# A change to a kernel

A Trainium2 kernel in Tile for eight cores. Each change is traced through the code before it is run; then its result is given, and at the end why.

## The inputs

From the reference program:

~~~python
kernel_name = 'mk_early_fusion_d1_tok_img768_r4_27a20b'
~~~

The reference program's inputs, by name, type and shape, before any split over the cores:

~~~text
x: bfloat16 [16, 3, 112, 112]
txt: bfloat16 [16, 128, 192]
L0_tok_W: bfloat16 [768, 192]
L0_tok_b: bfloat16 [192]
L0_tok_cls_token: bfloat16 [1, 1, 192]
L0_attn_w_qkv: bfloat16 [576, 192]
L0_attn_b_qkv: bfloat16 [576]
L0_attn_w_out: bfloat16 [192, 192]
L0_attn_b_out: bfloat16 [192]
L0_ffn_router_w: bfloat16 [8, 192]
L0_ffn_probe_w: bfloat16 [24, 192]
L0_ffn_router_emb: bfloat16 [8, 24]
L0_ffn_fatigue: bfloat16 [8]
L0_ffn_energy: bfloat16 [8]
L0_ffn_w_fast1: bfloat16 [8, 192, 768]
L0_ffn_w_slow1: bfloat16 [8, 192, 768]
L0_ffn_h_fast1: bfloat16 [8, 192, 768]
L0_ffn_m_gate1: bfloat16 [8]
L0_ffn_b1: bfloat16 [8, 768]
L0_ffn_w_fast2: bfloat16 [8, 768, 192]
L0_ffn_w_slow2: bfloat16 [8, 768, 192]
L0_ffn_h_fast2: bfloat16 [8, 768, 192]
L0_ffn_m_gate2: bfloat16 [8]
L0_ffn_b2: bfloat16 [8, 192]
~~~

## The kernel

This version passes the check below. Parts that the changes do not touch are left out, as marked.

~~~python
from concourse import bass, mybir
from concourse.libnrt import PhysicalAddress
from concourse.masks import make_identity
from concourse.replica_groups import get_dma_mask_from_physical, logical_to_physical_core_id
F32 = mybir.dt.float32
BF = mybir.dt.bfloat16
FH = mybir.dt.float16
U32 = mybir.dt.uint32
I32 = mybir.dt.int32
ET = mybir.EngineType
AF = mybir.ActivationFunctionType
ALU = mybir.AluOpType
AX = mybir.AxisListType
ALL = ("core_a", "core_b", "hbm")
GROUPS = [list(range(8))]
E_DIM = 192
NH = 12
# ... lines 18 to 25 left out
def kernel(tc, ins, outs):
    nc = tc.nc
    out = outs[0]
    V, S, P, T, SY = nc.vector, nc.scalar, nc.gpsimd, nc.tensor, nc.sync
    g = lambda n: ins["L0_ffn_" + n]
    KP = lambda a: 96 + a
    seg = lambda ap: ap.rearrange("p (s c) -> p s c", c=206)[:, :, 0:178]
    with (
        tc.sbuf_pool(name="sb", bufs=1) as sb,
        tc.sbuf_pool(name="hp", bufs=1) as hp,
    ):
        def ld(eng, shape, src, name):
            t = sb.tile(shape, BF, name=name)
            eng.dma_start(out=t[:], in_=src)
            return t
        tile = lambda shape, dt, name: sb.tile(shape, dt, name=name)
        xs = tile([48, 157, 16], BF, "xs")
# ... lines 43 to 49 stand in the diff
        wf1, hf1, ws1 = [tile([97, 2, 768], BF, n) for n in ("wf1", "hf1", "ws1")]
        wf2, hf2, ws2 = [tile([128, 6, E_DIM], BF, n) for n in ("wf2", "hf2", "ws2")]
        rw = tile([8, E_DIM], BF, "rw")
        pw = tile([24, E_DIM], BF, "pw")
        emb = tile([8, 24], BF, "emb")
        b2 = tile([8, E_DIM], BF, "b2")
        mg = tile([128, 2], BF, "mg")
        mg32 = tile([128, 2], F32, "mg32")
        ident = tile([128, 128], FH, "ident")
        identb = tile([128, 128], BF, "identb")
        indp = tile([1, 128], BF, "indp")
        indc = tile([1, 128], BF, "indc")
        nhalf = tile([128, 3], F32, "nhalf")
        w1m = tile([128, 2, 768], BF, "w1m")
        w2m = tile([128, 6, E_DIM], BF, "w2m")
# ... lines 65 to 71 stand in the diff
        qa = tile([128, 3, 384], FH, "qa")
        wqT = tile([97, 2, 2, NH, 32], FH, "wqT")
        wvT = tile([97, 2, E_DIM], FH, "wvT")
        woT = tile([97, 2, E_DIM], FH, "woT")
# ... lines 76 to 86 stand in the diff
        tri = tile([128, 128], BF, "tri")
        x2b = tile([128, 3, 256], BF, "x2b")
        ysb2 = [tile([128, 2, 512], BF, f"yb{i}") for i in range(2)]
# ... lines 90 to 96 stand in the diff
        def loads():
            V.memset(xs[:, 0:1, :], 0.0)
            V.memset(xs[:, 50:79, :], 0.0)
            for s in range(2):
                ld(P, h0t[64 * s : 64 * s + 64, :, :], ins["txt"].rearrange("i (p s) e -> s p i e", s=2)[s])
            ld(S, wtok[:], ins["L0_tok_W"].rearrange("(p x) e -> p x e", p=48))
            for c in range(3):
                for i in range(2):
                    ld((SY, P if c == 2 else S)[i], xw[16 * c : 16 * c + 16, i],
                       ins["x"][i, c, :, :].rearrange("(hp py) w -> py hp w", py=16))
            ld(SY, wqkv[:], ins["L0_attn_w_qkv"].rearrange("(p t) e -> p t e", t=8))
            ld(SY, brow[96:97, 0:576], ins["L0_attn_b_qkv"][:].unsqueeze(0))
            for t, n in ((wf1, "w_fast1"), (hf1, "h_fast1"), (ws1, "w_slow1")):
                ld(SY, t[0:96, :, :], g(n)[0, :, :].rearrange("(p a) f -> p a f", a=2))
# ... lines 111 to 118 stand in the diff
            ld(SY, b2[:], g("b2")[:, :])
            ld(SY, brow[96:97, 768:776], g("energy")[:].unsqueeze(0))
            ld(SY, brow[96:97, 776:784], g("fatigue")[:].unsqueeze(0))
        def constants():
            make_identity(nc, ident[:])
            ld(P, tokb[:], ins["L0_tok_b"][:].unsqueeze(0))
            ld(P, clsv[:], ins["L0_tok_cls_token"][0, :, :])
            for i in range(2):
                ld(P, mg[:, i : i + 1], g(f"m_gate{i + 1}")[:].unsqueeze(0).to_broadcast([128, 1]))
            P.memset(nhalf[:], -0.5)
            P.memset(indp[:], 0.0)
            P.memset(indp[:, 1:50], 1.0)
            P.memset(indp[:, 79:128], 1.0)
            P.memset(indc[:], 0.0)
            P.memset(indc[:, 0:1], 1.0)
            P.memset(indc[:, 78:79], 1.0)
            P.memset(ones[:], 1.0)
            V.memset(msp[:], 0.0)
            V.tensor_copy(identb[:], ident[:])
            V.memset(wqT[:], 0.0)
            V.memset(wqT[96:97, 1, 1, :, 16:17], 1.0)
            V.memset(xT[96:97, :, :], 1.0)
            V.memset(kT[:, :, 178:206], 0.0)
            V.memset(qT[:, :, 178:206], 0.0)
        def constants2():
            P.memset(vT[:, :, :, 16:17], 1.0)
# ... lines 145 to 152 stand in the diff
            P.memset(w1m[96:128, 1, :], 0.0)
            P.memset(t1[96:97, 1, :], 0.0)
            P.affine_select(out=tri[:], in_=ones[:], compare_op=ALU.is_ge, fill=0.0, base=0, pattern=[[1, 128]], channel_multiplier=-1)
        t1 = tile([97, 2, 768], BF, "t1")
        t2 = tile([128, 6, E_DIM], BF, "t2")
        fl = lambda t: t.rearrange("p m c -> p (m c)")
        def scale2():
            S.activation(fl(t2[:]), fl(ws2[:]), AF.Copy, scale=mg32[:, 1:2])
        def add1():
            V.tensor_tensor(out=fl(wf1[0:96]), in0=fl(wf1[0:96]), in1=fl(hf1[0:96]), op=ALU.add)
        def scale1():
            V.tensor_scalar(out=fl(t1[0:96]), in0=fl(ws1[0:96]), scalar1=mg32[0:96, 0:1], scalar2=None, op0=ALU.mult)
        def merge1(a):
            src = lambda t: t[0 : 96 + a, a, :].rearrange("p (k m) -> p m k", m=6)
            P.tensor_tensor(out=w1m[0 : 96 + a, a, :].rearrange("p (m k) -> p m k", m=6), in0=src(t1), in1=src(wf1), op=ALU.add)
        def add2():
            P.tensor_tensor(out=fl(wf2[:]), in0=fl(wf2[:]), in1=fl(hf2[:]), op=ALU.add)
        def spread():
            with tc.collective(replica_groups=GROUPS, shared_outs=[w1all[:], w2all[:]], sems=2) as cc:
                s1, s2 = cc.sems
                def cast(dst, src, sem):
                    return cc.remote_dma_broadcast_einops(
                        dst[:].rearrange("p r a f -> p r (a f)"), fl(src[:]), remote_sem=sem, repeat="R p f -> S p R f")
                i1 = cast(w1all, w1m, s1)
                late_memsets()
                P.tensor_tensor(out=fl(w2m[:]), in0=fl(wf2[:]), in1=fl(t2[:]), op=ALU.add)
                i2 = cast(w2all, w2m, s2)
                cc.wait_inc(s1, i1, acquire=[w1all[:]])
                cc.wait_inc(s2, i2, acquire=[w2all[:]])
        def late_memsets():
            P.memset(x2b[:, :, 96:128], 0.0)
            P.memset(x2b[:, :, 224:256], 0.0)
            P.memset(x2b[:, :, 224:225], 1.0)
# ... lines 186 to 194 stand in the diff
            st = hp.tile([128, 6], F32, name=f"st{name}")
            V.bn_stats(out=st[:], in_=src)
            mv = hp.tile([128, 2], F32, name=f"mv{name}")
            V.bn_aggr(out=mv[:], in_=st[:])
            ve = hp.tile([128, 1], F32, name=f"ve{name}")
            V.tensor_scalar(out=ve[:], in0=mv[:, 1:2], scalar1=1e-5, scalar2=None, op0=ALU.add)
            rs = hp.tile([128, 1], F32, name=f"rs{name}")
            P.tensor_tensor(out=rs[:], in0=ve[:], in1=nhalf[:, 0:1], op=ALU.pow)
            return mv, rs
        def ln_norm(src, st, name):
            xn = hp.tile([128, E_DIM], FH, name=f"xn{name}")
            V.tensor_scalar(out=xn[:], in0=src, scalar1=st[0][:, 0:1], scalar2=st[1][:], op0=ALU.subtract, op1=ALU.mult)
            return xn
        with tc.psum_pool(name="psB", bufs=3) as psB:
            sct = lambda dt=F32, shape=None: psB.tile(shape or [128, 4, 256], dt, name="sc")
            po1 = psB.tile([128, 512], F32, name="po1", bufs=1)
            po02 = psB.tile([128, 2, 256], F32, name="po02", bufs=1)
            pe = po1[:, 0:E_DIM]
            def untranspose(pt, xn):
                for a in range(2):
                    T.transpose(pt[:, a, :], xn[:, 96 * a : 96 * a + 96], ident[:])
            with tc.manual_schedule(engines={ET.PE, ET.DVE, ET.Activation, ET.Pool, ET.SP}):
                loads()
                constants()
                for i in range(10):
                    T.matmul(po02[:].rearrange("p a f -> p (a f)"), lhsT=msp[:, 0, 0, :, :].rearrange("p j d -> p (j d)"),
                             rhs=msp[:].rearrange("p t g j d -> p (t g j d)")[:, 0:512], start=True, stop=True)
                sa = [ln_stats(h0[t], f"a{t}") for t in (0, 2)]
                xn0 = ln_norm(h0[0], sa[0], "a0")
                xn2 = ln_norm(h0[2], sa[1], "a2")
                for x in range(16):
                    T.matmul(pe, lhsT=xs[:, 0:128, x], rhs=wtok[:, x, :], start=(x == 0), stop=False)
                T.matmul(pe, lhsT=indp[:], rhs=tokb[:], start=False, stop=False)
# ... lines 228 to 233 stand in the diff
                T.matmul(pval, lhsT=indp[:], rhs=ones[0:1, 0:1], start=True, stop=False)
                T.matmul(pval, lhsT=indc[:], rhs=ones[0:1, 0:1], start=False, stop=True)
                pt0 = sct(FH, [96, 2, 128])
                untranspose(pt0, xn0)
                V.tensor_copy(xT[0:96, :, 0:128], pt0[:])
                pt2 = sct(FH, [96, 2, 128])
                untranspose(pt2, xn2)
                S.copy(xT[0:96, :, 256:384], pt2[:])
                pwq = sct(BF, [96, 2, 1024])
                for a in range(2):
                    for t in range(8):
                        T.transpose(pwq[:, a, 72 * t : 72 * t + 72], wqkv[:, t, 96 * a : 96 * a + 96], identb[0:72, 0:72])
# ... lines 246 to 248 left out
                for a in range(2):
                    S.mul(wdst(a, 0), wsrch(a, 0), 0.25)
                S.mul(wqT[96:97, 1, 0, :, 0:16], brow[96:97, 0:192].rearrange("p (h d) -> p h d", h=NH), 0.25)
                xn1 = ln_norm(h0p[:], s1, "a1")
# ... lines 253 to 255 left out
                V.tensor_copy(wqT[96:97, 1, 1, :, 0:16], brow[96:97, 192:384].rearrange("p (h d) -> p h d", h=NH))
                pt1 = sct(FH, [96, 2, 128])
                untranspose(pt1, xn1)
                S.copy(xT[0:96, :, 128:256], pt1[:])
                padv = hp.tile([128, 1], F32, name="padv")
                V.tensor_scalar(out=padv[:], in0=pval, scalar1=99.0, scalar2=-99.0, op0=ALU.mult, op1=ALU.add)
                V.tensor_scalar(out=iot[:, 1, :], in0=iot[:, 1, :], scalar1=padv[:], scalar2=None, op0=ALU.add)
                def project(gq):
                    for qk in (1, 0):
                        pp = sct(F32, [128, 1024])
                        for a in range(2):
                            T.matmul(pp[:, 0:356], lhsT=wqT[0 : KP(a), a, qk, 4 * gq : 4 * gq + 4, :], rhs=seg(xT[0 : KP(a), a, :]), start=(a == 0), stop=(a == 1))
                        (V.tensor_copy if gq == 2 or gq + qk == 0 else S.copy)(seg((qT, kT)[qk][:, gq, :]), pp[:, 0:356].rearrange("p (s c) -> p s c", s=2))
                def values():
                    pv = sct()
                    for t in range(3):
                        for a in range(2):
                            T.matmul(pv[:, t, 0:192], lhsT=xT[0 : KP(a), a, 128 * t : 128 * t + 128], rhs=wvT[0 : KP(a), a, :], start=(a == 0), stop=(a == 1))
                    pvv = pv[:, :, 0:192].rearrange("p t (h d) -> p t h d", h=NH)
                    V.tensor_copy(vT[:, :, :, 0:16], pvv[:, 0:3:2])
                    V.tensor_copy(vP[0:50, 0, :, 0:16], pvv[0:50, 1])
                    V.tensor_copy(vP[64:128, 1, :, 0:16], pvv[64:128, 1])
                    V.memset(vP[64:78, 1, :, :], 0.0)
                def scores(ps, kind, gq, jp, lhs, rhs, w):
                    for i in range(2):
                        for jj in range(2):
                            j = 2 * jp + jj
                            if kind == "T":
                                c0, m, off, slot = 256 * i, 128, 0, i
                            else:
                                c0, m, off, slot = 128 + 64 * i, 64, 64 * i, 0
                            T.matmul(ps[off : off + m, 2 * jj + slot, 0:178],
                                     lhsT=lhs[32 * j : 32 * j + 32, gq, c0 : c0 + m],
                                     rhs=rhs[32 * j : 32 * j + 32, gq, 206 * i : 206 * i + 178],
                                     start=True, stop=True, tile_position=(32 * j, off))
                def maxes(gq, kind, jp):
                    ps = sct()
                    scores(ps, kind, gq, jp, qT, kT, 0)
                    js = slice(2 * jp, 2 * jp + 2)
                    pv = ps[:].rearrange("p (j t) c -> p j t c", j=2)
                    if kind == "T":
                        V.tensor_reduce(out=msp[:, 0::2, gq, js, 16].rearrange("p t j -> p j t"), in_=pv[:, :, :, 0:178], axis=AX.X, op=ALU.max, negate=True)
                    else:
                        V.tensor_reduce(out=msp[:, 1, gq, js, 16], in_=pv[:, :, 0, 0:178], axis=AX.X, op=ALU.max, negate=True)
                def fold(gq):
                    pm = sct(F32, [128, 1024])
                    T.matmul(pm[:, 0:384], lhsT=ident[:], rhs=qT[:, gq, 0:384], start=True, stop=False)
                    for t in range(3):
                        T.matmul(pm[:, 128 * t : 128 * t + 128], lhsT=msp[:, t, gq, :, :].rearrange("p j d -> p (j d)"), rhs=ident[:], start=False, stop=(t == 2))
                    S.copy(qa[:, gq, :], pm[:, 0:384])
                def exps(gq, kind, jp):
                    ps = sct()
                    scores(ps, kind, gq, jp, kT, qa, 1)
# ... lines 309 to 339 stand in the diff
                merge1(0)
                merge1(1)
                for a in range(2):
                    S.copy(wvT[0:96, a, :].rearrange("e (p t) -> e p t", t=8), wsrc(a, 2).rearrange("e t p -> e p t"))
                S.copy(wvT[96:97, 1, :], brow[96:97, 384:576])
                for n, u in enumerate(units):
                    maxes(0, *u)
                    if n == 0:
                        project(1)
# ... lines 349 to 354 stand in the diff
                        maxes(gq + 1, *u)
                        if n == 0:
                            fold(gq)
                        else:
                            exps(gq, *units[n - 1])
                        if gq == 0 and n == 1:
                            project(2)
# ... lines 362 to 483 stand in the diff
                iob = iot[:].unsqueeze(2).to_broadcast([128, 3, 2, 8])
# ... lines 485 to 490 stand in the diff
                for t in range(3):
                    for j in range(2):
                        T.matmul(ptot, lhsT=ones[:], rhs=mm[:, t, j, :, :], start=(t + j == 0), stop=(t + j == 3))
                for t in range(3):
                    seq = [(tri, t, j) for j in range(2)] + [(ones, u, j) for u in range(t) for j in range(2)]
                    for n, (w, u, j) in enumerate(seq):
                        T.matmul(prk[:, t, :], lhsT=w[:], rhs=mm[:, u, j, 0, :], start=(n == 0), stop=(n == len(seq) - 1))
                cnt = hp.tile([1, 16], I32, name="cnt")
                msum = hp.tile([128, 3, 8], F32, name="msum")
                V.tensor_tensor(out=msum[:], in0=mm[:, :, 0, 0, :], in1=mm[:, :, 1, 0, :], op=ALU.add)
                V.tensor_scalar(out=cnt[:, 0:8], in0=ptot[0:1, 0, :], scalar1=1.0, scalar2=None, op0=ALU.max)
                V.tensor_copy(cnt[:, 8:16], ptot[0:1, 1, :])
                rk = sb.tile([128, 3, 8], F32, name="rk")
                V.tensor_tensor(out=rk[:], in0=prk, in1=msum[:], op=ALU.mult)
                offs = sb.tile([128, 1, 8], F32, name="offs")
# ... lines 506 to 508 left out
        gs = [sb.tile([128, 3, NMAX], BF, name=f"gs{i}") for i in range(3)]
        xg = [sb.tile([128, 2, 512], BF, name=f"xg{i}") for i in range(3)]
        hr = [sb.tile([128, 2, 512], BF, name=f"hr{i}") for i in range(3)]
        hx = [sb.tile([128, 6, 512], BF, name=f"hx{i}") for i in range(2)]
        gp = sb.tile([128, 3, 2, 768], FH, name="gp")
        gpa = sb.tile([128, 3, 768], FH, name="gpa")
        gpT = sb.tile([128, 6, 384], FH, name="gpT")
        with tc.psum_pool(name="psD", bufs=4) as psD:
# ... lines 517 to 520 left out
            def gather(e):
                px = psD.tile([128, 2, 512], F32, name="pp")
                for a in range(2):
                    for t in range(3):
                        T.matmul(sh(px[:, a, 0:NMAX], T, e), lhsT=x2b[:, t, 128 * a : 128 * a + 128], rhs=sh(gs[e % 3][:, t, :], T, e), start=(t == 0), stop=(t == 2))
                S.activation(sh(xg[e % 3][:, :, 0:NMAX], S, e), sh(px[:, :, 0:NMAX], S, e), AF.Copy)
            def fc1(e, mps):
                for mp in mps:
# ... lines 529 to 534 left out
                    if e < 5 and mp > 0:
                        S.activation(sh(r[:, :, 0:NMAX], S, e), sh(ph[:, :, 0:NMAX], S, e), AF.Relu)
                    else:
                        V.tensor_scalar(out=sh(r[:, :, 0:NMAX], V, e), in0=sh(ph[:, :, 0:NMAX], V, e), scalar1=0.0, scalar2=None, op0=ALU.max)
                    S.activation(sh(hx[e % 2][:, 2 * mp : 2 * mp + 2, 0:NMAX], S, e), sh(r[:, :, 0:NMAX], S, e), AF.Square)
            def fc2(e):
# ... lines 541 to 544 left out
                if e < 4:
                    S.activation(sh(ysb2[e % 2][:, :, 0:NMAX], S, e), sh(py[:, :, 0:NMAX], S, e), AF.Copy)
                else:
                    V.tensor_scalar(out=sh(ysb2[e % 2][:, :, 0:NMAX], V, e), in0=sh(py[:, :, 0:NMAX], V, e), scalar1=1.0, scalar2=None, op0=ALU.mult)
                (V if e == 7 else P).tensor_copy(ysort[:, :, bass.ds(orr[e], NMAX)], ysb2[e % 2][:, :, 0:NMAX])
            def scat(k):
                pt = psD.tile([128, 2, 1024], FH, name="pp")
                for t in range(3):
                    T.transpose(pt[:, 0, 128 * t : 128 * t + 128], gpa[:, t, 128 * k : 128 * k + 128], ident[:])
                S.copy(gpT[:, k, :], pt[:, 0, 0:384])
# ... lines 555 to 558 left out
            slot = sb.tile([128, 3, 2], F32, name="slot")
            g12 = sb.tile([128, 3, 2, 1], F32, name="g12")
            gT = sb.tile([8, 3, 128], BF, name="gT")
            def slots():
                rko = hp.tile([128, 3, 1, 8], F32, name="rko")
                V.tensor_tensor(out=rko[:, :, 0, :], in0=rk[:], in1=offs[:].to_broadcast([128, 3, 8]), op=ALU.add)
                rks = hp.tile([128, 3, 2, 8], F32, name="rks")
                V.tensor_tensor(out=rks[:], in0=mm[:, :, :, 0, :], in1=rko[:].to_broadcast([128, 3, 2, 8]), op=ALU.mult)
                d = hp.tile([128, 3, 1], F32, name="d")
                V.tensor_tensor(out=d[:], in0=mx[:, :, 1:2], in1=mx[:, :, 0:1], op=ALU.subtract)
                V.tensor_reduce(out=slot[:], in_=rks[:], axis=AX.X, op=ALU.add)
                ex = hp.tile([128, 3, 1], F32, name="ex")
                S.activation(ex[:], d[:], AF.Exp)
                return ex
            def gating(ex):
                d = hp.tile([128, 3, 1], F32, name="d1")
                V.tensor_scalar(out=d[:], in0=ex[:], scalar1=1.0, scalar2=None, op0=ALU.add)
                V.reciprocal(out=g12[:, :, 0, :], in_=d[:])
                V.tensor_tensor(out=g12[:, :, 1, :], in0=g12[:, :, 0, :], in1=ex[:], op=ALU.mult)
            def bias_gates():
                gm = hp.tile([128, 3, 2, 8], F32, name="gm")
                V.tensor_tensor(out=gm[:], in0=mm[:, :, :, 0, :], in1=g12[:].to_broadcast([128, 3, 2, 8]), op=ALU.mult)
                gb = hp.tile([128, 3, 8], BF, name="gb")
                V.tensor_tensor(out=gb[:], in0=gm[:, :, 0, :], in1=gm[:, :, 1, :], op=ALU.add)
                return gb
            def bias_transpose(gb):
                pg = psD.tile([8, 3, 128], BF, name="pp")
                for t in range(3):
                    T.transpose(pg[:, t, :], gb[:, t, :], identb[:])
                S.copy(gT[:], pg[:])
            def weights(t):
                for j in range(2):
                    V.tensor_scalar(out=gp[:, t, j, :], in0=iotf[:], scalar1=slot[:, t, j : j + 1], scalar2=g12[:, t, j, :], op0=ALU.is_equal, op1=ALU.mult)
                P.tensor_tensor(out=gpa[:, t, :], in0=gp[:, t, 0, :], in1=gp[:, t, 1, :], op=ALU.add)
            with tc.manual_schedule(engines={ET.PE, ET.DVE, ET.Activation}):
                load_counts(ET.PE, T, [])
                load_counts(ET.Activation, S, [(512, 2)])
# ... lines 596 to 624 left out
            yk = sb.tile([128, 6, E_DIM], BF, name="yk")
            pa = [psD.tile([128, 2, 512], F32, name="pp") for i in range(2)]
            po = [pa[0][:, 0, 0:192], pa[0][:, 1, 0:192], pa[1][:, 0, 0:192]]
            with tc.manual_schedule(engines={ET.PE, ET.DVE, ET.Activation}):
                for t in range(3):
                    T.matmul(po[t], lhsT=gT[:, t, :], rhs=b2[:], start=True, stop=False)
                def untr(k2):
                    pt = psD.tile([128, 2, 1024], BF, name="pp")
                    for j in range(2):
                        ks = slice(128 * (2 * k2 + j), 128 * (2 * k2 + j) + 128)
                        T.transpose(pt[:, 0, 192 * j : 192 * j + 128], ysort[:, 0, ks], identb[:])
                        T.transpose(pt[:, 0, 192 * j + 128 : 192 * j + 192], ysort[64:128, 1, ks], identb[64:128, 64:128])
                    (V.tensor_copy if k2 == 1 else S.copy)(yk[:, 2 * k2 : 2 * k2 + 2, :], pt[:, 0, 0:384])
                def accum(k):
                    for t in (1, 0, 2):
                        T.matmul(po[t], lhsT=gpT[:, k, 128 * t : 128 * t + 128], rhs=yk[:, k, :], start=False, stop=(k == 5))
# ... lines 641 to 647 left out
                ysb = [sb.tile([128, E_DIM], BF, name=f"ysb{t}") for t in range(3)]
                for t in (1, 0, 2):
                    V.tensor_tensor(out=ysb[t][:], in0=po[t], in1=acc[:, t, :], op=ALU.add)
        with tc.collective(replica_groups=GROUPS, shared_outs=[evp[:], evt[:]], sems=3) as cc:
            ov = out.rearrange("(r i) n c -> i n r c", i=2)
            of = out.rearrange("(r i) n c -> i r (n c)", i=2)
            for arm in tc.SwitchCoreId([ET.Pool, ET.SP, ET.Activation], n=128):
# ... lines 655 to 662 left out
                if rank == 0:
                    total = sum(get_dma_mask_from_physical(phys[r], phys[0]).bit_count() for r in range(8))
                    cc.wait_inc(cc.sems[0], total, acquire=[evp[:]])
                    SY.dma_start(out=ov[0, 0:50], in_=evp[0:50, :, :])
                    S.dma_start(out=ov[1, 0:50], in_=evp[78:128, :, :])
                    for i, eng in ((0, SY), (1, S)):
                        cc.wait_inc(cc.sems[1 + i], 2 * total, acquire=[evt[64 * i : 64 * i + 64]])
                        eng.dma_start(out=of[i, :, 50 * E_DIM : 178 * E_DIM].rearrange("r (p f) -> p r f", f=2 * E_DIM),
                                      in_=evt[64 * i : 64 * i + 64, :, :, :].rearrange("p r s c -> p r (s c)"))
~~~

## The check

Each version is built for the chip and then run in the instruction-level simulator with its race detector on. The run must end, and the outputs must be finite and agree with the reference within bounds. A version can fail by a data race, a semaphore race, a deadlock, NaN or inf, wrong values, a read of memory that it has not written, or a refusal by the build. The simulator fills memory that was never written with NaN and refuses most reads of bytes that still belong to an earlier tile. Tile gives a tile its slot at its first write; tiles of one tag take their slots in the order in which the code first writes them, while other ready work may be reordered; a deadlock over slots is found when the kernel is built. The race detector takes semaphore waits and drains, with what follows from them, as order. Queue order serves between TensorE's matmuls and transposes, except in the row-tile case below; on another engine it does not order a compute instruction's write after an earlier compute instruction's read, whatever the distance. It also counts as data races, when nothing orders them, two engines on one PSUM bank and 32-partition quadrant, reads included; two matmuls from different row tiles of one tiling mode into one bank and quadrant; and two Pool instructions in which different Q7 cores both read or both write the same 16 partitions, the cores being counted from each operand's start partition. A wait on an engine's compute instruction covers its earlier compute instructions. Most reads of SBUF or PSUM bytes last written under another tensor's name are refused, padding included.

## Change 1, to the kernel above

~~~diff
--- before.py
+++ after.py
@@ -43,7 +43,7 @@
         h0t = tile([128, 2, E_DIM], BF, "h0t")
         wtok = tile([48, 16, E_DIM], BF, "wtok")
         wqkv = tile([72, 8, E_DIM], BF, "wqkv")
-        wout = tile([96, 2, E_DIM], BF, "wout")
+        wout = tile([96, 2, E_DIM + 1], BF, "wout")
         tokb = tile([1, E_DIM], BF, "tokb")
         clsv = tile([1, E_DIM], BF, "clsv")
         brow = tile([97, 576 + 192 + 16], BF, "brow")
@@ -65,7 +65,7 @@
         w1all = tile([128, 8, 2, 768], BF, "w1all")
         w2all = tile([128, 8, 6, E_DIM], BF, "w2all")
         xT = tile([97, 2, 412], FH, "xT")
-        x2T = tile([97, 2, 412], FH, "x2T")
+        h0T = tile([96, 2, 3, 128], FH, "h0T")
         oT = tile([97, 2, 3, 128], FH, "oT")
         qT = tile([128, 3, 412], FH, "qT")
         kT = tile([128, 3, 412], FH, "kT")
@@ -76,11 +76,9 @@
         msp = tile([128, 3, 3, 4, 32], FH, "msp")
         vT = tile([128, 2, NH, 17], FH, "vT")
         vP = tile([128, 2, NH, 17], FH, "vP")
-        PL = NH * 178 + 32
-        pT02 = tile([128, 2, PL], FH, "pT02")
-        pT1 = tile([128, PL], FH, "pT1")
-        pv02 = pT02[:, :, 16 : PL - 16].rearrange("p i (h q) -> p h i q", h=NH)
-        pv1 = pT1[:, 16 : PL - 16].rearrange("p (h q) -> p h q", h=NH)
+        pT02 = tile([128, NH, 2, 178], FH, "pT02")
+        pT1 = tile([128, NH, 206], FH, "pT1")
+        pf02 = pT02[:].rearrange("p h i q -> p (h i q)")
         iot = tile([128, 3, 8], F32, "iot")
         iotf = tile([128, 768], FH, "iotf")
         ones = tile([128, 128], BF, "ones")
@@ -90,7 +88,10 @@
         ysort = tile([128, 2, 1080], BF, "ysort")
         evp = tile([128, 8, E_DIM], BF, "evp")
         evt = tile([128, 8, 2, E_DIM], BF, "evt")
-        wr = tile([97, 2, 40], FH, "wr")
+        wrN = tile([96, 2, 40], FH, "wrN")
+        wz = tile([97, 2, 40], FH, "wz")
+        bias = tile([128, 8], F32, "bias")
+        h0q = tile([128, E_DIM], FH, "h0q")
         xw = xs[:, 1:157, :].rearrange("p (i t) x -> p i (t x)", i=2)[:, :, 0:784].rearrange("p i (h w) -> p i h w", h=7)
         def ld(eng, t, src):
             eng.dma_start(out=t, in_=src)
@@ -111,8 +112,8 @@
             ld(SY, wf1[96:97, 1, :], g("b1")[:, :])
             for t, n in ((wf2, "w_fast2"), (hf2, "h_fast2"), (ws2, "w_slow2")):
                 ld(SY, t[:], g(n)[0, :, :].rearrange("(p m) c -> p m c", m=6))
-            ld(SY, wout[:], ins["L0_attn_w_out"].rearrange("(p t) e -> p t e", t=2))
-            ld(SY, brow[96:97, 576:768], ins["L0_attn_b_out"][:].unsqueeze(0))
+            ld(SY, wout[:, :, 0:E_DIM], ins["L0_attn_w_out"].rearrange("(p t) e -> p t e", t=2))
+            ld(SY, wout[:, :, E_DIM : E_DIM + 1], ins["L0_attn_b_out"].rearrange("(p t) -> p t", t=2).unsqueeze(2))
             ld(SY, rw[:], g("router_w")[:, :])
             ld(SY, pw[:], g("probe_w")[:, :])
             ld(SY, emb[:], g("router_emb")[:, :])
@@ -145,8 +146,8 @@
             P.memset(vP[:], 0.0)
             P.memset(vP[0:50, 0, :, 16:17], 1.0)
             P.memset(vP[64:128, 1, :, 16:17], 1.0)
-            for p in (pT02[:, :, 0:16], pT02[:, :, PL - 16 : PL], pT1[:, 0:16], pT1[:, PL - 16 : PL]):
-                P.memset(p, 1.0)
+            P.memset(pT1[:, :, 0:14], 1.0)
+            P.memset(pT1[:, :, 192:206], 1.0)
             P.iota(iot[:], pattern=[[0, 3], [1, 8]], base=0, channel_multiplier=0, allow_small_or_imprecise_dtypes=True)
             P.iota(iotf[:], pattern=[[1, 768]], base=1, channel_multiplier=0, allow_small_or_imprecise_dtypes=True)
             P.memset(w1m[96:128, 0, :], 0.0)
@@ -186,9 +187,7 @@
             for i in range(2):
                 P.memset(ysb2[i][:, :, 0:356], 0.0)
             P.memset(ysort[:, :, 712:768], 0.0)
-            P.memset(x2T[96:97, :, :], 1.0)
             P.memset(oT[96:97, :, :, :], 1.0)
-            P.memset(wr[96:97, :, :], 0.0)
         h0p = sb.tile([128, E_DIM], F32, name="h0p")
         h0 = [h0t[:, 0, :], h0p[:], h0t[:, 1, :]]
         def ln_stats(src, name):
@@ -228,6 +227,7 @@
                 T.matmul(pe, lhsT=indc[:], rhs=clsv[:], start=False, stop=True)
                 s1 = ln_stats(pe, "a1")
                 S.copy(h0p[:], pe)
+                S.copy(h0q[:], pe)
                 add1()
                 constants2()
                 pval = po1[:, 256:257]
@@ -309,31 +309,87 @@
                     pv = ps[:].rearrange("p (j t) c -> p j t c", j=2)
                     h = 4 * gq + 2 * jp
                     if kind == "T":
-                        S.activation(pv02[:, h : h + 2, :, :], pv[:, :, :, 0:178], AF.Exp)
+                        S.activation(pT02[:, h : h + 2, :, :], pv[:, :, :, 0:178], AF.Exp)
                     else:
-                        S.activation(pv1[:, h : h + 2, :], pv[:, :, 0, 0:178], AF.Exp)
+                        S.activation(pT1[:, h : h + 2, 14:192], pv[:, :, 0, 0:178], AF.Exp)
                 def av(gq, ts):
                     for t in ts:
                         for h in range(4 * gq, 4 * gq + 4):
                             hs = slice(17 * h, 17 * h + 17)
-                            c0 = 16 + h * 178
-                            if t != 1:
-                                i = t // 2
-                                c0 += 50 * i
-                                T.matmul(po02[:, i, hs], lhsT=pT02[:, i, c0 : c0 + 128], rhs=vT[:, i, h, :], start=True, stop=False)
-                                T.matmul(po02[:, i, hs], lhsT=pT1[:, c0 : c0 + 128], rhs=vP[:, i, h, :], start=False, stop=True)
-                            else:
-                                av1(h, 1)
-                                if h % 4 < 3 or h == NH - 1:
-                                    av1(h, 0)
-                                if h % 4 == 0 and h:
-                                    av1(h - 1, 0)
-                def av1(h, i):
-                    hs = slice(17 * h, 17 * h + 17)
-                    c1 = 16 + h * 178 + (128 if i == 0 else -14)
-                    o_ = po1[64 * i : 64 * i + 64, hs]
-                    T.matmul(o_, lhsT=pT02[:, i, c1 : c1 + 64], rhs=vT[:, i, h, :], start=True, stop=False)
-                    T.matmul(o_, lhsT=pT1[:, c1 : c1 + 64], rhs=vP[:, i, h, :], start=False, stop=True)
+                            for i in (t // 2,) if t != 1 else (0, 1):
+                                if t != 1:
+                                    o_, w, q = po02[:, i, hs], 128, 50 * i
+                                else:
+                                    o_, w, q = po1[64 * i : 64 * i + 64, hs], 64, (-14 if i else 128)
+                                c0 = (2 * h + i) * 178 + q
+                                T.matmul(o_, lhsT=pf02[:, c0 : c0 + w], rhs=vT[:, i, h, :], start=True, stop=False)
+                                T.matmul(o_, lhsT=pT1[:, h, 14 + q : 14 + q + w], rhs=vP[:, i, h, :], start=False, stop=True)
+                sq = hp.tile([8, 24], F32, name="sq")
+                nsq = hp.tile([8, 2], F32, name="nsq")
+                rn = hp.tile([8, 1], F32, name="rn")
+                ef = hp.tile([97, 8], F32, name="ef")
+                efh = hp.tile([97, 8], FH, name="efh")
+                def router_norm():
+                    V.tensor_tensor(out=sq[:], in0=emb[:], in1=emb[:], op=ALU.mult)
+                    V.tensor_reduce(out=nsq[:, 0:1], in_=sq[:], axis=AX.X, op=ALU.add)
+                    V.tensor_scalar(out=nsq[:, 1:2], in0=nsq[:, 0:1], scalar1=1e-24, scalar2=None, op0=ALU.max)
+                    P.tensor_tensor(out=rn[:], in0=nsq[:, 1:2], in1=nhalf[0:8, 0:1], op=ALU.pow)
+                gn = hp.tile([8, 1], F32, name="gn")
+                rwb = hp.tile([8, E_DIM], F32, name="rwb")
+                rwc = hp.tile([8, E_DIM], FH, name="rwc")
+                pwc = hp.tile([24, E_DIM], FH, name="pwc")
+                embu = hp.tile([8, 24], FH, name="embu")
+                ebT = hp.tile([24, 8], FH, name="ebT")
+                cm = hp.tile([24, 2], F32, name="cm")
+                def router_rows():
+                    V.tensor_tensor(out=gn[:], in0=nsq[:, 0:1], in1=rn[:], op=ALU.mult)
+                    V.tensor_reduce(out=cm[:, 0:1], in_=pw[:], axis=AX.X, op=ALU.add)
+                    V.tensor_scalar(out=gn[:], in0=gn[:], scalar1=0.02 / E_DIM, scalar2=0.02 / E_DIM, op0=ALU.mult, op1=ALU.add)
+                    V.tensor_scalar(out=cm[:, 0:1], in0=cm[:, 0:1], scalar1=-1.0 / E_DIM, scalar2=None, op0=ALU.mult)
+                    V.tensor_scalar(out=rwb[:], in0=rw[:], scalar1=gn[:], scalar2=None, op0=ALU.add)
+                    V.tensor_scalar(out=pwc[:], in0=pw[:], scalar1=cm[:, 0:1], scalar2=None, op0=ALU.add)
+                    V.tensor_reduce(out=cm[0:8, 1:2], in_=rwb[:], axis=AX.X, op=ALU.add)
+                    V.tensor_scalar(out=embu[:], in0=emb[:], scalar1=rn[:], scalar2=0.02, op0=ALU.mult, op1=ALU.mult)
+                    V.tensor_scalar(out=cm[0:8, 1:2], in0=cm[0:8, 1:2], scalar1=-1.0 / E_DIM, scalar2=None, op0=ALU.mult)
+                    V.tensor_tensor(out=ef[96:97, :], in0=brow[96:97, 768:776], in1=brow[96:97, 776:784], op=ALU.subtract)
+                    V.tensor_scalar(out=rwc[:], in0=rwb[:], scalar1=cm[0:8, 1:2], scalar2=None, op0=ALU.add)
+                    V.tensor_scalar(out=efh[96:97, :], in0=ef[96:97, :], scalar1=0.1, scalar2=None, op0=ALU.mult)
+                def out_weights():
+                    pw_ = sct(BF, [97, 2, 1024])
+                    for t in range(2):
+                        for a in range(2):
+                            T.transpose(pw_[0 : KP(a), t, 96 * a : 96 * a + 96], wout[:, t, 96 * a : 96 * a + KP(a)], identb[0:96, 0:96])
+                    for a in range(2):
+                        V.tensor_copy(woT[0 : KP(a), a, :].rearrange("e (f t) -> e t f", t=2), pw_[0 : KP(a), :, 96 * a : 96 * a + 96])
+                def router_cols():
+                    pr_ = sct(FH, [96, 2048])
+                    T.transpose(pr_[0:24, 0:8], embu[:], ident[0:8, 0:8])
+                    for t in range(2):
+                        T.transpose(pr_[:, 64 + 40 * t : 72 + 40 * t], rwc[:, t::2], ident[0:8, 0:8])
+                        T.transpose(pr_[:, 80 + 40 * t : 104 + 40 * t], pwc[:, t::2], ident[0:24, 0:24])
+                    V.tensor_copy(ebT[:], pr_[0:24, 0:8])
+                    src = pr_[:, 64:144].rearrange("p (t f) -> p t f", t=2)
+                    V.tensor_copy(wrN[:, :, 0:8], src[:, :, 0:8])
+                    V.tensor_copy(wrN[:, :, 16:40], src[:, :, 16:40])
+                def router_out():
+                    pal = sct(F32, [128, 1024])
+                    for t in range(2):
+                        T.matmul(pal[0:96, 8 * t : 8 * t + 8], lhsT=pwc[:, t::2], rhs=ebT[:], start=True, stop=True)
+                    T.matmul(pal[:, 32:40], lhsT=xT[96:97, 0, 0:128], rhs=efh[96:97, :], start=True, stop=True)
+                    V.tensor_copy(wrN[:, :, 8:16], pal[0:96, 0:16].rearrange("p (t f) -> p t f", t=2))
+                    V.tensor_copy(bias[:], pal[:, 32:40])
+                    for a in range(2):
+                        for t in range(2):
+                            T.matmul(pal[0 : KP(a), 512 + 64 * a : 552 + 64 * a], lhsT=wout[:, t, 96 * a : 96 * a + KP(a)], rhs=wrN[:, t, :], start=(t == 0), stop=(t == 1))
+                    for a in range(2):
+                        V.tensor_copy(wz[0 : KP(a), a, :], pal[0 : KP(a), 512 + 64 * a : 552 + 64 * a])
+                def raw_transpose():
+                    for t in range(3):
+                        src, i_, dt = (h0q[:], ident, FH) if t == 1 else (h0[t], identb, BF)
+                        pt = sct(dt, [96, 2, 128])
+                        for c in range(2):
+                            T.transpose(pt[:, c, :], src[:, c::2], i_[:])
+                        V.tensor_copy(h0T[:, :, t, :], pt[:])
                 units = [("T", 0), ("T", 1), ("P", 0), ("P", 1)]
                 scale1()
                 project(0)
@@ -349,6 +405,7 @@
                     if n == 1:
                         scale2()
                 add2()
+                router_norm()
                 spread()
                 for gq in range(2):
                     for n, u in enumerate(units):
@@ -362,122 +419,83 @@
                         if gq == 0 and n == 2:
                             values()
                     exps(gq, *units[3])
+                router_rows()
+                av(0, (0,))
                 fold(2)
+                av(0, (2,))
                 exps(2, *units[0])
+                out_weights()
                 exps(2, *units[1])
-                av(0, (0, 2, 1))
+                av(0, (1,))
+                router_cols()
                 exps(2, *units[2])
+                av(1, (0,))
+                router_out()
                 exps(2, *units[3])
-                av(1, (0, 2, 1))
-                pw_ = sct(BF, [96, 2, 1024])
-                for t in range(2):
-                    for a in range(2):
-                        T.transpose(pw_[:, t, 96 * a : 96 * a + 96], wout[:, t, 96 * a : 96 * a + 96], identb[0:96, 0:96])
-                for t in range(2):
-                    V.tensor_copy(woT[0:96, :, t::2], pw_[:, t, 0:192].rearrange("p (a f) -> p a f", a=2))
-                V.tensor_copy(woT[96:97, 1, :], brow[96:97, 576:768])
-                sq = hp.tile([8, 24], F32, name="sq")
-                nsq = hp.tile([8, 2], F32, name="nsq")
-                V.tensor_tensor(out=sq[:], in0=emb[:], in1=emb[:], op=ALU.mult)
-                V.tensor_reduce(out=nsq[:, 0:1], in_=sq[:], axis=AX.X, op=ALU.add)
-                V.tensor_scalar(out=nsq[:, 1:2], in0=nsq[:, 0:1], scalar1=1e-24, scalar2=None, op0=ALU.max)
-                rn = hp.tile([8, 1], F32, name="rn")
-                P.tensor_tensor(out=rn[:], in0=nsq[:, 1:2], in1=nhalf[0:8, 0:1], op=ALU.pow)
-                ef = hp.tile([97, 8], F32, name="ef")
-                V.tensor_tensor(out=ef[96:97, :], in0=brow[96:97, 768:776], in1=brow[96:97, 776:784], op=ALU.subtract)
-                V.tensor_scalar(out=wr[96:97, 1, 0:8], in0=ef[96:97, :], scalar1=0.1, scalar2=None, op0=ALU.mult)
-                gn = hp.tile([8, 1], F32, name="gn")
-                V.tensor_tensor(out=gn[:], in0=nsq[:, 0:1], in1=rn[:], op=ALU.mult)
-                V.tensor_scalar(out=gn[:], in0=gn[:], scalar1=0.02 / E_DIM, scalar2=0.02 / E_DIM, op0=ALU.mult, op1=ALU.add)
-                rwb = hp.tile([8, E_DIM], FH, name="rwb")
-                V.tensor_scalar(out=rwb[:], in0=rw[:], scalar1=gn[:], scalar2=None, op0=ALU.add)
-                embu = hp.tile([8, 24], FH, name="embu")
-                V.tensor_scalar(out=embu[:], in0=emb[:], scalar1=rn[:], scalar2=0.02, op0=ALU.mult, op1=ALU.mult)
-                pr_ = sct(FH, [96, 2048])
-                T.transpose(pr_[0:24, 0:8], embu[:], ident[0:8, 0:8])
-                for a in range(2):
-                    T.transpose(pr_[:, 16 + 8 * a : 24 + 8 * a], rwb[:, 96 * a : 96 * a + 96], ident[0:8, 0:8])
-                ebT = hp.tile([24, 8], FH, name="ebT")
-                V.tensor_copy(ebT[:], pr_[0:24, 0:8])
-                V.tensor_copy(wr[0:96, :, 0:8], pr_[:, 16:32].rearrange("p (a f) -> p a f", a=2))
-                av(2, (0, 2, 1))
-                pal = sct(F32, [96, 4, 256])
-                ppt = sct(BF, [96, 2048])
-                for a in range(2):
-                    T.matmul(pal[:, 2 * a, 0:8], lhsT=pw[:, 96 * a : 96 * a + 96], rhs=ebT[:], start=True, stop=True)
-                    T.transpose(ppt[:, 24 * a : 24 * a + 24], pw[:, 96 * a : 96 * a + 96], identb[0:24, 0:24])
-                S.copy(wr[0:96, :, 8:16], pal[:, 0:3:2, 0:8])
-                S.copy(wr[0:96, :, 16:40], ppt[:, 0:48].rearrange("p (a f) -> p a f", a=2))
-                pos = [po02[:, 0, 0:204], po1[:, 0:204], po02[:, 1, 0:204]]
-                pos = [p.rearrange("p (h d) -> p h d", h=NH) for p in pos]
-                acc = sb.tile([128, 3, E_DIM], F32, name="acc")
+                raw_transpose()
+                av(1, (2, 1))
+                po = [po02[:, 0, 0:204], po1[:, 0:204], po02[:, 1, 0:204]]
+                po = [p.rearrange("p (h d) -> p h d", h=NH) for p in po]
+                z = [po1[:, 256 + 64 * t : 296 + 64 * t] for t in range(3)]
+                acc = tile([128, 3, E_DIM], F32, "acc")
                 ons = [hp.tile([128, NH, 16], FH, name=f"on{t}") for t in range(3)]
-                rcs = [hp.tile([128, NH, 1], F32, name=f"rc{t}") for t in range(3)]
-                st2 = [None] * 3
-                def stage1a(t):
-                    V.reciprocal(out=rcs[t][:], in_=pos[t][:, :, 16:17])
-                def stage1b(t):
-                    V.tensor_tensor(out=ons[t][:], in0=pos[t][:, :, 0:16], in1=rcs[t][:].to_broadcast([128, NH, 16]), op=ALU.mult)
-                    pt = sct(FH, [96, 2, 128])
-                    untranspose(pt, ons[t][:].rearrange("p h d -> p (h d)"))
-                    S.copy(oT[0:96, :, t, :], pt[:])
-                def stage2(t):
-                    pj = sct(F32, [128, 1024])[:, 0:E_DIM]
-                    for a in range(2):
-                        T.matmul(pj, lhsT=oT[0 : KP(a), a, t, :], rhs=woT[0 : KP(a), a, :], start=(a == 0), stop=(a == 1))
-                    V.tensor_tensor(out=acc[:, t, :], in0=pj, in1=h0[t], op=ALU.add)
-                    st2[t] = ln_stats(acc[:, t, :], f"b{t}")
-                prs = {}
-                def stage3(t):
-                    xn = ln_norm(acc[:, t, :], st2[t], f"b{t}")
-                    P.tensor_copy(x2b[:, t, :].rearrange("p (a c) -> p a c", a=2)[:, :, 0:96], xn[:].rearrange("p (c a) -> p a c", a=2))
-                    pt = sct(FH, [96, 2, 128])
-                    untranspose(pt, xn)
-                    S.copy(x2T[0:96, :, 128 * t : 128 * t + 128], pt[:])
-                ns = hp.tile([128, 3], F32, name="ns")
-                ni = hp.tile([128, 3], F32, name="ni")
+                mv2 = [hp.tile([128, 2], F32, name=f"mvb{t}") for t in range(3)]
                 lg = hp.tile([128, 3, 8], F32, name="lg")
                 mx = hp.tile([128, 3, 8], F32, name="mx")
                 mi = hp.tile([128, 3, 8], U32, name="mi")
                 pq = hp.tile([128, 3, 24], F32, name="pq")
-                def stage4(t):
-                    pr = prs[t] = po1[:, 256 + 64 * t : 256 + 64 * t + 40]
+                ns = hp.tile([128, 3], F32, name="ns")
+                vg = hp.tile([128, 3, 2], F32, name="vg")
+                rr = hp.tile([128, 3, 2], F32, name="rr")
+                def s_attend(t):
+                    av(2, (t,))
+                rcs = [hp.tile([128, NH, 1], F32, name=f"rc{t}") for t in range(3)]
+                def s_rec(t):
+                    V.reciprocal(out=rcs[t][:], in_=po[t][:, :, 16:17])
+                def s_norm(t):
+                    V.tensor_tensor(out=ons[t][:], in0=po[t][:, :, 0:16], in1=rcs[t][:].to_broadcast([128, NH, 16]), op=ALU.mult)
+                def s_turn(t):
+                    for c in range(2):
+                        T.matmul(z[t], lhsT=h0T[:, c, t, :], rhs=wrN[:, c, :], start=(c == 0), stop=False)
+                    pt = sct(FH, [96, 2, 128])
+                    untranspose(pt, ons[t][:].rearrange("p h d -> p (h d)"))
+                    S.copy(oT[0:96, :, t, :], pt[:])
+                def s_proj(t):
+                    pj = sct(F32, [128, 1024])[:, 0:E_DIM]
                     for a in range(2):
-                        T.matmul(pr, lhsT=x2T[0 : KP(a), a, 128 * t : 128 * t + 128], rhs=wr[0 : KP(a), a, :], start=(a == 0), stop=(a == 1))
-                    S.activation(pq[:, t, :], pr[:, 16:40], AF.Square, accum_out=ns[:, t : t + 1])
-                def stage5(t):
-                    V.tensor_scalar(out=ns[:, t : t + 1], in0=ns[:, t : t + 1], scalar1=1e-24, scalar2=None, op0=ALU.max)
-                    P.tensor_tensor(out=ni[:, t : t + 1], in0=ns[:, t : t + 1], in1=nhalf[:, 0:1], op=ALU.pow)
-                def stage6(t):
-                    V.tensor_scalar(out=lg[:, t, :], in0=prs[t][:, 8:16], scalar1=ni[:, t : t + 1], scalar2=None, op0=ALU.mult)
-                    V.tensor_tensor(out=lg[:, t, :], in0=prs[t][:, 0:8], in1=lg[:, t, :], op=ALU.add)
-                def stage7(t):
+                        T.matmul(pj, lhsT=oT[0 : KP(a), a, t, :], rhs=woT[0 : KP(a), a, :], start=(a == 0), stop=(a == 1))
+                    for a in range(2):
+                        T.matmul(z[t], lhsT=oT[0 : KP(a), a, t, :], rhs=wz[0 : KP(a), a, :], start=False, stop=(a == 1))
+                    V.tensor_tensor(out=acc[:, t, :], in0=pj, in1=h0[t], op=ALU.add)
+                    S.activation(pq[:, t, :], z[t][:, 16:40], AF.Square, accum_out=ns[:, t : t + 1])
+                def s_stat(t):
+                    st = hp.tile([128, 6], F32, name=f"stb{t}")
+                    V.bn_stats(out=st[:], in_=acc[:, t, :])
+                    return st
+                sts = {}
+                def s_stat1(t):
+                    sts[t] = s_stat(t)
+                def s_stat2(t):
+                    V.bn_aggr(out=mv2[t][:], in_=sts[t][:])
+                def s_guard1(t):
+                    V.tensor_scalar(out=vg[:, t, 0:1], in0=mv2[t][:, 1:2], scalar1=1e-5, scalar2=None, op0=ALU.add)
+                def s_guard2(t):
+                    V.scalar_tensor_tensor(out=vg[:, t, 1:2], in0=vg[:, t, 0:1], scalar=1e-24, in1=ns[:, t : t + 1], op0=ALU.mult, op1=ALU.max)
+                def s_pow(t):
+                    P.tensor_tensor(out=rr[:, t, :], in0=vg[:, t, :], in1=nhalf[:, 0:2], op=ALU.pow)
+                def s_log1(t):
+                    V.scalar_tensor_tensor(out=lg[:, t, :], in0=z[t][:, 0:8], scalar=rr[:, t, 0:1], in1=bias[:], op0=ALU.mult, op1=ALU.add)
+                def s_log2(t):
+                    V.scalar_tensor_tensor(out=lg[:, t, :], in0=z[t][:, 8:16], scalar=rr[:, t, 1:2], in1=lg[:, t, :], op0=ALU.mult, op1=ALU.add)
+                def s_max(t):
                     V.max(out=mx[:, t, :], in_=lg[:, t, :])
+                def s_idx(t):
                     V.max_index(out=mi[:, t, :], in_max=mx[:, t, :], in_values=lg[:, t, :])
-                stage1a(0)
-                stage1a(2)
-                stage1b(0)
-                stage1b(2)
-                stage1a(1)
-                stage2(0)
-                stage1b(1)
-                stage2(2)
-                stage3(0)
-                stage2(1)
-                stage3(2)
-                stage4(0)
-                stage3(1)
-                stage4(2)
-                stage5(0)
-                stage4(1)
-                stage5(2)
-                stage6(0)
-                stage5(1)
-                stage6(2)
-                stage7(0)
-                stage7(2)
-                stage6(1)
-                stage7(1)
+                steps = [s_attend, s_rec, s_norm, s_turn, s_proj, s_stat1, s_stat2, s_guard1, s_guard2, s_pow, s_log1, s_log2, s_max, s_idx]
+                for k in range(len(steps) + 2):
+                    for lag, t in enumerate((0, 2, 1)):
+                        if 0 <= k - lag < len(steps):
+                            steps[k - lag](t)
                 P.memset(evp[0:1, 0, 0:2], 0.0)
                 P.memset(evt[0:1, 0, 0, 0:2], 0.0)
                 mm = hp.tile([128, 3, 2, 2, 8], BF, name="mm")
@@ -485,6 +503,9 @@
                 mib = mi[:, :, 0:2].unsqueeze(3).to_broadcast([128, 3, 2, 8])
                 V.tensor_tensor(out=mm[:, :, :, 0, :], in0=iob, in1=mib, op=ALU.is_equal)
                 V.tensor_tensor(out=mm[:, :, :, 1, :], in0=iob, in1=mib, op=ALU.is_gt)
+                for t in (0, 2, 1):
+                    V.tensor_scalar(out=x2b[:, t, :].rearrange("p (a c) -> p a c", a=2)[:, :, 0:96], in0=acc[:, t, :].rearrange("p (c a) -> p a c", a=2),
+                                    scalar1=mv2[t][:, 0:1], scalar2=rr[:, t, 0:1], op0=ALU.subtract, op1=ALU.mult)
                 pcnt = po02[:].rearrange("p a f -> p (a f)")
                 ptot = pcnt[:, 0:16].rearrange("p (k e) -> p k e", k=2)
                 prk = pcnt[:, 256:280].rearrange("p (k e) -> p k e", k=3)
~~~

### Trace

1. The hunks in order:
   - `wout` is widened to 193 columns; column 192 will hold `b_out`.
   - `x2T` is replaced by `h0T` [96,2,3,128].
   - `pT02` becomes [128,NH,2,178] and `pT1` [128,NH,206], with flat view `pf02`.
   - `wr` is replaced by `wrN`, `wz`, `bias` and `h0q`.
   - Loads: `b_out` goes into `wout` instead of `brow`.
   - Memsets: `pT1` pads replace the old ends; the `x2T` and `wr` memsets are removed.
   - `S.copy(h0q[:], pe)` is added.
   - `exps` and `av` are reindexed. Helpers `router_norm`, `router_rows`, `out_weights`, `router_cols`, `router_out` and `raw_transpose` are added, using tag "sc".
   - The stages become `steps`, run with lags; `z[t]` sits in `po1` columns 256 upward.
   - `x2b` is now normalised by V after `mm`.

2. Attention layout. Is any byte of `pT02` or `pT1` read unwritten? In `av`, h=0, t=0 gives `c0 = 0`, width 128. At t=2, i=1, q=50, so `c0 = 178+50 = 228` and the end is 356, exactly the end of that slot. At t=1, i=0, `c0 = 128`, end 192, which takes 14 columns of the i=1 slot. At t=1, i=1, `c0 = 178-14 = 164`, end 228. For h=11, i=1, t=2 the end is 23*178+178 = 4272, the whole row. In `pT1`, i=0 reads 142 to 206 and i=1 reads 0 to 64; columns 14:192 come from the activation, 0:14 and 192:206 from `P.memset(pT1...)`. Each read stays in its own head, so `av(0,(0,))` after `exps(0, *units[3])`, and `av(1,(0,))` after gq=1 has finished, find everything written. Closed.

3. New weights. `wout[:, t, 96 * a : 96 * a + KP(a)]` at a=1 is columns 96 to 193, so the transpose into `pw_` has 97 output partitions, and row 96 carries `b_out`. `woT[0:97, 1]` therefore gets the bias row that `brow` used to give. Column 192 is written by its own DMA before use. The rearrangement `(p t)` matches `e (f t) -> e t f`. Closed.

4. Router sources. `wrN` columns 0:8 and 16:40 come from `pr_` offsets 64+40t to 72+40t and 80+40t to 104+40t, all transposed first. Columns 8:16 come from `pal`. The gaps of `pr_` (72 to 80) are never copied, because the two copies are split. `embu`, `rwc`, `pwc`, `gn` and `rn` are written in `router_rows` and `router_norm` before `router_cols`. `efh` is written only in row 96 and read only in row 96; `xT[96:97]` is 1.0 from `constants`. Closed.

5. Interleaved accumulation. Does one `z` start clear another's bits in `po1`? The Trainium skill's PSUM page states that `first_mm` clears the whole bank over the quadrants written. With lags, k=2 holds `s_norm(0)`, `s_rec(2)`, `s_attend(1)`, the last `po1` attention write. k=3 holds `s_turn(0)`; k=4 `s_proj(0)` then `s_turn(2)`; k=5 `s_proj(2)` then `s_turn(1)`; k=6 `s_proj(1)`. Each `z` group is closed by `stop=(a == 1)` before the next one starts, and attention data in columns 0:204 keeps its bytes. Closed.

6. Arithmetic. `rwc` and `pwc` are centred over the row, so `z` = acc·wrN needs no mean term. `rr` holds (var+eps)^-0.5 and the inverse norm, and the guard multiplies 1e-24 by var+eps, consistent with the unscaled `ns`. `x2b` uses `mv2` and `rr`, and its layout `(c a)` to `(a c)` is unchanged. Operand legality: each `scalar_tensor_tensor` has at most one PSUM tensor input. Mixed BF and FH operands also occur in the printed `gpT`/`yk` matmul. Nothing wrong appears.

7. `router_out`, row tiles. `pal = sct(F32, [128, 1024])` covers two banks: columns 0 to 511 and 512 to 1023. First trips:
   - t=0: `pal[0:96, 0:8]`, `lhsT=pwc[:, 0::2]`, `rhs=ebT[:]`; K=24 on partitions 0 to 23, row tile 0.
   - t=1: `pal[0:96, 8:16]`, the same row tile.
   - then `pal[:, 32:40]`, `lhsT=xT[96:97, 0, 0:128]`, `rhs=efh[96:97, :]`; K=1 on partition 96, row tile 96.
   
   Are the first two and the third on different row tiles of one mode? The Trainium skill's TensorE page says the row position follows from where `lhsT` and `rhs` start in SBUF: 0 and 96. K=24 and K=1 each fit one 32-row group; M=96 and M=128 both need the full column width. That gives one mode of 32 by 128, at rows 0 and 96.

8. Do they share a bank and quadrant? Columns 0:16 and 32:40 both lie in bank one of `pal`. Partitions 0 to 95 and 0 to 127 share quadrants 0, 1 and 2. The columns are disjoint, but the PSUM page places the conflict at bank and quadrant, and says different row tiles may not access one bank at the same time, leaving the ordering to software.

9. Does anything order them? No statement stands between the t loop and the `pal[:, 32:40]` matmul. Its inputs, `efh` from V in `router_rows` and `xT`, were ready long before. Any wait it carries is on VectorE or earlier work that does not depend on the two matmuls just before it: the first V instruction reading `pal` comes after it. Queue order on TensorE does not serve across row tiles of one tiling mode that write one bank and quadrant. `scores` shows the contrast: its tiles j and j+1 write slots `2 * jj + slot` of 256 floats, so jj=0 and jj=1 land in different banks. This access has no such separation.

10. Neighbours. The second-bank groups at 512 and 576 use K=96 from partition 0, in another bank. `raw_transpose` uses K=128. `s_turn` and `s_proj` use K=96 or 97 from partition 0. None repeats the pattern. Slots of "sc" stay at three tiles of two banks, plus `po1` and `po02`: eight banks in all.

11. Weighing: layout, bias row, accumulation groups and writers all close. What remains is the K=1 matmul at row 96 beside the K=24 matmuls at row 0 in one bank and quadrant, with nothing ordering them on any schedule. The residual doubt is whether unstated tile positions put the K=24 matmuls in a different mode. The forecast is a data race reported in `router_out`.

Verdict before the run: it fails with a data race (chance of passing: 24 in 100).

### Result

The version failed with a data race.

~~~text
concourse.bass_interp.WorkerRaceCondition: Worker process crashed during simulation: 1 (exit code 1), 2 (exit code 1), 3 (exit code 1), 4 (exit code 1), 5 (exit code 1), 6 (exit code 1), 7 (exit code 1), 8 (exit code 1)
Worker 1 raised bass_rust.PsumBankConflict: PSUM bank conflict (core 0): PE WRITE(sc_630) and the earlier PE WRITE(sc_630) both use PSUM bank 4, partitions 0-31, and nothing orders them: the earlier instruction is PE instruction #450 and engine PE is only synchronized with PE instructions through #422. PSUM collision: two Tensor Engine matmuls from different row tiles (stationary operands at SBUF partitions 0 and 96, tiling mode 32x128) write the same PSUM bank quadrant (partitions 0-95 and 0-127) without ordering. The PE array runs different row tiles of one tiling mode concurrently; on trn2  [cut]
Prior Instruction I-632 :  PE Matmult out=[dt.float32@sc_630_set+8:[[1024, 96], [1, 8]]] in=[dt.float16@ebT_342_set:[[8, 24], [1, 8]], dt.float16@pwc_340_set+1:[[192, 24], [2, 96]]] start_tensor_calc=True stop_tensor_calc=True tile_size=(32, 128) tile_position=(0, 0) ldweights=False  layer=timed_kernel
Current Instruction I-633 :  PE Matmult out=[dt.float32@sc_630_set+32:[[1024, 128], [1, 8]]] in=[dt.float16@efh_336_set+768:[[8, 1], [1, 8]], dt.float16@xT_129_set+79104:[[824, 1], [1, 128]]] start_tensor_calc=True stop_tensor_calc=True tile_size=(32, 128) tile_position=(96, 0) ldweights=False  update:S[PE_88]+=11 layer=timed_kernel
Prior Instruction Traceback:
File "kernel.py", line 433, in kernel
router_out()
File "kernel.py", line 377, in router_out
T.matmul(pal[0:96, 8 * t : 8 * t + 8], lhsT=pwc[:, t::2], rhs=ebT[:], start=True, stop=True)
~~~

## Trying a fix

Steps 7 to 9 found it. Prior I-632 (`pwc`, position (0, 0), offset +8) is the t=1 matmul; current I-633 (`efh`, position (96, 0), offset +32) is the bias matmul; both write `sc_630`, bank 4. The bias result needs the other bank, written again only after its copy.

~~~diff
--- before.py
+++ after.py
@@ -376,7 +376,7 @@
                     for t in range(2):
                         T.matmul(pal[0:96, 8 * t : 8 * t + 8], lhsT=pwc[:, t::2], rhs=ebT[:], start=True, stop=True)
-                    T.matmul(pal[:, 32:40], lhsT=xT[96:97, 0, 0:128], rhs=efh[96:97, :], start=True, stop=True)
+                    T.matmul(pal[:, 512:520], lhsT=xT[96:97, 0, 0:128], rhs=efh[96:97, :], start=True, stop=True)
                     V.tensor_copy(wrN[:, :, 8:16], pal[0:96, 0:16].rearrange("p (t f) -> p t f", t=2))
-                    V.tensor_copy(bias[:], pal[:, 32:40])
+                    V.tensor_copy(bias[:], pal[:, 512:520])
                     for a in range(2):
                         for t in range(2):
~~~

Columns 512:520 lie in the second bank of `pal`, so rows 0 and 96 no longer meet in one bank. The later a=0 group overwrites these columns, so it must wait for the copy into `bias`, which itself waited for the K=1 matmul. No space is added. The remaining risk is a fault hidden behind the first: `raw_transpose`, the lagged `steps` and the router's rounding have not yet been shown to pass. Chance of passing: 80 in 100.

The patched version passed the check.

The run shows no fault left for this check to find; the patched version was not run on a chip. The message names only the t=1 matmul, but the t=0 matmul stood in the same conflict with the K=1 matmul, and the patch parts both from it. The patch cures it: the K=24 matmuls and the K=1 matmul now write different banks. The try's words that rows 0 and 96 no longer meet in one bank hold for the K=24 matmuls only. The K=96 groups, which also start at partition 0, write the K=1 matmul's bank, and the copy into `bias` puts them after it. So the second-bank group at a=0 must now wait for the copy into `bias` as well as for `wrN`. Nothing of the change is taken back, and no other printed place needs the same mend.

## Why change 1 failed

The deciding rule is on the Trainium skill's PSUM page: different row tiles may not access one bank at the same time, and software must order them. Before the change, energy minus fatigue was row 96 of `wr` and entered the K=97 router matmul, so `pal` held no K=1 matmul at partition 96. On trn2 the same page measured such pairs raising error 1004, or silently wrong sums at one or two columns, so a chip run is exposed too; this pair was not run there.

The trace in hindsight. The forecast was right, by the real cause, which steps 7 to 9 decided. The message confirms the mode and so settles the doubt left in step 11 about unstated tile positions. Step 2's bounds recount: 228 to 356, 164 to 228, and 23*178+178 = 4272. Two statements are false in part. Step 10 gives `s_turn` only K=96 or 97, but its `untranspose` of `ons[t]` contracts over 128 partitions. Step 1 has all the new helpers use tag "sc", but `router_norm` and `router_rows` take no PSUM tile. Step 10's "None repeats the pattern" holds, and the patched version's pass agrees with it. Its list skips `router_cols`, whose transposes contract over 8 and 24 partitions, all from partition 0. Neither the slips nor the omission change the verdict.

To carry over. When a matmul that uses only part of the array's rows is added beside another of the same tiling mode in one PSUM bank, compare the start partitions of their SBUF operands: different row tiles in one bank and quadrant need an order, even with disjoint columns.
